# A change to a kernel

A Trainium2 kernel in raw Bass. Each change is traced through the code before it is run; then its result is given, and at the end why.

## The inputs

From the reference program:

~~~python
kernel_name = 'mk_adj_resnorm_d1_adj_256_247aac'
_drawn_inputs = setup_inputs
def setup_inputs(seed: int = 0):
    np.random.seed(seed)
    _w = jnp.asarray
    def _rec_inputs():
        import jax
        import jax.numpy as jnp
        _gk = jax.random.key(seed)
        x = -0.0005207 + 1.001 * jax.random.normal(jax.random.fold_in(_gk, 1), (8192, 256), jnp.float32)
        _w = (1.0 + jnp.arange(8192, dtype=jnp.float32)) ** -0.5
        _w = _w / _w.mean()
        _pij = jnp.clip(0.00390625 * _w[:, None] * _w[None, :], 0.0, 1.0)
        _a = jax.random.uniform(jax.random.fold_in(_gk, 2), (8192, 8192)) < _pij
        _af = _a.astype(jnp.float32)
        adj = _af
        return x, adj
    x, adj = _rec_inputs()
    def _L0_gnn_setup():
        import jax, jax.numpy as jnp
        import numpy as np
        N = 8192
        IN_DIM = 512
        HID = 256
        REL_DIM = 256
        key = jax.random.key(seed)
        ks = jax.random.split(key, 8)
        s = 1.0 / np.sqrt(IN_DIM)
        return {'relation': jax.random.normal(ks[0], (N, REL_DIM), dtype=jnp.float32), 'context': jax.random.normal(ks[1], (N, IN_DIM), dtype=jnp.float32), 'adj_tensor': jax.random.randint(ks[2], (N, N), 0, 2).astype(jnp.float32), 'W_common': jax.random.normal(ks[3], (HID, IN_DIM), dtype=jnp.float32) * s, 'w_left': jax.random.normal(ks[4], (HID,), dtype=jnp.float32) * (1.0 / np.sqrt(HID)), 'b_left': jax.random.normal(ks[5], (), dtype=jnp.float32) * 0.01, 'w_right': jax.random.normal(ks[6], (HID,), dtype=jnp.float32) * (1.0 / np.sqrt(HID)), 'b_right': jax.random.normal(ks[7], (), dtype=jnp.float32) * 0.01}
    _L0_gnn_all = _L0_gnn_setup()
    _L0_gnn_in = {k: v for k, v in _L0_gnn_all.items() if k in ('context', 'W_common', 'w_left', 'b_left', 'w_right', 'b_right', )}
    del _L0_gnn_all
    return {
        "x": x,
        "adj": adj,
        "L0_gnn_context": _L0_gnn_in["context"],
        "L0_gnn_W_common": _L0_gnn_in["W_common"],
        "L0_gnn_w_left": _L0_gnn_in["w_left"],
        "L0_gnn_b_left": _L0_gnn_in["b_left"],
        "L0_gnn_w_right": _L0_gnn_in["w_right"],
        "L0_gnn_b_right": _L0_gnn_in["b_right"],
    }
def setup_inputs(seed=0):
    import zlib
    import numpy as np
    out = dict(_drawn_inputs(seed))
    spreads = {}
    factors = {}
    for name, (base, spread) in spreads.items():
        noise = np.random.default_rng([zlib.crc32(name.encode()), seed]).standard_normal(out[name].shape)
        drawn = base * np.exp(spread * noise) if base else spread * noise
        out[name] = jnp.asarray(drawn.astype(out[name].dtype))
    for name, factor in factors.items():
        out[name] = (out[name] * factor).astype(out[name].dtype)
    return out
~~~

## The kernel

This version passes the check below. Parts that the changes do not touch are left out, as marked.

~~~python
import math
import concourse.bass as bass
from concourse import mybir
from contextlib import ExitStack
F32 = mybir.dt.float32
F16 = mybir.dt.float16
I32 = mybir.dt.int32
ALU = mybir.AluOpType
ACT = mybir.ActivationFunctionType
AX = mybir.AxisListType
def build(nc, x, adj, ctx_in, w_common, w_left, b_left, w_right, b_right, out):
    N, D = x.shape
    CIN = ctx_in.shape[1]
    HID = w_common.shape[0]
    P = 128
    Q = 4
    B = P // Q
    NQ = N // Q
    JB = NQ // B
    NS = N // B
    SG = P // B
    NG = N // P
    XW = D + 2
    NB = 4
    NY = 4
    CT = 8
    NCH = JB // CT
    XCH = [(0, 16), (16, 32), (32, 48), (48, 56), (56, 64)]
    NX = len(XCH)
    SW = 4
# ... lines 31 to 37 stand in the diff
    FSCALE = 2.0 ** 14
    PSCALE = 2.0 ** 15
# ... lines 40 to 46 stand in the diff
    GEN = 19
    stack = ExitStack()
    with stack:
        def sb(name, shape, dt=F32):
            return stack.enter_context(nc.sbuf_tensor(name, shape, dt))
        def sem(name):
            return stack.enter_context(nc.semaphore(name))
        X = sb("X", [P, JB, XW])
        T = sb("T", [P, 2, JB, P])
        xs2 = sb("xs2", [P, HB, D])
        strip = sb("strip", [P, NB, NQ])
        gw = sb("gw", [P, NQ])
        arow = sb("arow", [P, NS])
        ident = sb("ident", [P, P])
        ones = sb("ones", [B, P])
        R = sb("R", [P, Q, B])
        r = sb("r", [P, JB])
# ... lines 64 to 70 stand in the diff
        SS = sb("SS", [P, JB // SW])
        rT = sb("rT", [P, JB])
        wcol = sb("wcol", [P, 2, HID // P])
        bias = sb("bias", [P, 2])
        small = sb("small", [P, 80])
# ... lines 76 to 82 stand in the diff
        X16 = Xflat.bitcast(F16).rearrange("p (j w) -> p j w", w=2 * XW)
        T16 = T[:, :, :, :].rearrange("p b j m -> p (b j m)").bitcast(F16).rearrange(
            "p (b j m e) -> p b j m e", b=2, j=JB, e=2)
        word16 = word[:, :].bitcast(F16).rearrange("p (j e) -> p j e", e=2)
        Thalf = [T[:, o, :, :].rearrange("p j m -> p (j m)") for o in range(2)]
        CW = CT * CIN
        ctx_home = [Thalf[1][:, 0:CW], Thalf[1][:, CW:2 * CW], Thalf[0][:, 0:CW], Thalf[0][:, CW:2 * CW]]
        ctx_home += [Xflat[:, c * CW:(c + 1) * CW] for c in range(4)]
        cstage = [home.rearrange("p (t k) -> p t k", k=CIN) for home in ctx_home]
        xs1 = Thalf[1].rearrange("p (j d) -> p j d", d=D)
        W = strip[:, 3, 0:2 * CIN].rearrange("p (h k) -> p h k", h=2)
        wrep = strip[:, 3, 2 * CIN:2 * CIN + 4 * P].rearrange("p (c h m) -> p c h m", c=2, h=2)
        def xrows(j, n=1):
# ... lines 96 to 122 stand in the diff
        gw16 = gw[:, :].bitcast(F16)
        s_id = sem("identity_ready")
        s_one = sem("ones_ready")
        s_w = sem("weights_in")
        s_wc = sem("weight_vectors_in")
        s_b = sem("biases_in")
        s_ctx = [sem(f"context_in{s}") for s in range(NCH)]
        s_lc = sem("group_context_in")
        s_const = sem("selectors_ready")
# ... lines 132 to 138 stand in the diff
        s_wrep = sem("w_replicated")
        s_v = sem("v_ready")
        s_dot = sem("dots_done")
        s_lr = sem("right_ready")
        s_stat = sem("r_extremes_by_partition")
        s_bc = sem("maxima_transposed")
        s_dg = sem("maxima_on_diagonal")
        s_all = sem("maxima_on_all_partitions")
        s_amx = sem("maxima_copied")
        s_set = sem("vector_setup_steps")
# ... lines 149 to 154 stand in the diff
        s_Fx = sem("x_factors_ready")
        s_xh = sem("x_high_ready")
        s_xl = sem("x_low_ready")
        s_xf = sem("x_scaled_in_place")
        s_xp = sem("x_low_ready_by_pool")
        s_one_col = sem("ones_column_steps")
        s_adj = [sem(f"adj_in{b}") for b in range(NB)]
# ... lines 162 to 166 left out
        s_gen = sem("general_steps")
# ... lines 168 to 179 left out
        s_store = [sem(f"rows_stored{o}") for o in range(NY)]
        block = stack.enter_context(nc.Block())
        def strip_quarter(queue, n, q):
            queue.dma_start(strip[q * B:(q + 1) * B, n % NB, :],
                            adj[n * B:(n + 1) * B, q * NQ:(q + 1) * NQ]).then_inc(s_adj[n % NB], 16)
        def x_quarter(queue, c, q):
            j0, j1 = XCH[c]
            queue.dma_start(xrows(j0, j1 - j0)[q * B:(q + 1) * B, :, :],
                            x[q * NQ + j0 * B:q * NQ + j1 * B, :].rearrange("(j p) d -> p j d", p=B)).then_inc(s_x[c], 16)
        @block.sync
        def _(sp):
            def load_strip(n):
                for q in (0, 2, 1, 3):
                    strip_quarter(sp, n, q)
            def store(g):
                sp.wait_ge(s_out, g + 1)
                sp.dma_start(out[g * P:(g + 1) * P, :], y[:, g % NY, :]).then_inc(s_store[g % NY], 16)
            def load_xrow(g):
                if g >= 2:
                    sp.wait_ge(s_res, g - 1)
# ... lines 200 to 206 stand in the diff
            sp.dma_start(W, w_common.rearrange("(p h) k -> p h k", p=P)).then_inc(s_w, 16)
            for c, v in enumerate((w_right, w_left)):
                sp.dma_start(wcol[:, c, :], v.rearrange("(p h) -> p h", p=P)).then_inc(s_wc, 16)
            for c in range(2):
                load_context(c)
            load_left_rows(0)
            for c in range(2, NCH):
                load_context(c)
            for c, v in enumerate((b_right, b_left)):
                sp.dma_start(bias[:, c:c + 1], v.broadcast_to([P, 1])).then_inc(s_b, 16)
            sp.wait_ge(s_v, 2)
            for n in range(NB):
                for q in (0, 1):
# ... lines 220 to 236 stand in the diff
                    b = n // LW + 2
                    sp.wait_ge(s_ld, LB * b)
                    load_left_rows(b)
                if k == 2 and g >= 2:
                    load_xrow(g)
                if k == 2 and g >= 3:
                    store(g - 3)
            for g in range(NG - 3, NG):
                store(g)
            for o in range(NY):
                sp.wait_ge(s_store[o], 16 * (NG // NY))
        @block.gpsimd
        def _(pool):
# ... lines 250 to 267 stand in the diff
            for g in range(NG):
                o = g % NY
                pool.wait_ge(s_var, g + 1)
                nc.gpsimd.tensor_scalar(st(4, o), st(3, o), 1.0 / D, EPS, ALU.mult, ALU.add).then_inc(s_ve, 1)
                pool.wait_ge(s_ve, g + 1)
                nc.gpsimd.tensor_tensor(st(5, o), st(4, o), power, ALU.pow).then_inc(s_rstd, 1)
                pool.wait_ge(s_rstd, g + 1)
                nc.gpsimd.tensor_tensor(st(6, o), st(2, o), st(5, o), ALU.mult).then_inc(s_nmr, 1)
        @block.tensor
        def _(pe):
            pe.wait_ge(s_w, 16)
            pe.wait_ge(s_wrep, 1)
            for c, v in enumerate((ps[0], vl)):
                for h in range(2):
                    m = nc.tensor.matmul(v[:, 0:CIN], wrep[:, c, h, :], W[:, h, :], start=(h == 0), stop=(h == 1))
                m.then_inc(s_v, 1)
# ... lines 284 to 290 stand in the diff
            spread_left(0)
            pe.wait_ge(s_id, 2)
            pe.wait_ge(s_one, 2)
            pe.wait_ge(s_stat, 2)
            nc.tensor.transpose(pt[0:2, P:2 * P], mx2, ident[:, :]).then_inc(s_bc, 1)
            pe.wait_ge(s_dg, 1)
            nc.tensor.matmul(pt[:, 2 * P:2 * P + 2], ones[0:2, :], diag[0:2, 0:2], start=True, stop=True).then_inc(s_all, 1)
            pe.wait_ge(s_sc, 1)
            nc.tensor.transpose(pt[0:1, P:2 * P], ssx, ident[:, :]).then_inc(s_bc, 1)
            pe.wait_ge(s_dg, 2)
            nc.tensor.matmul(pt[:, 2 * P:2 * P + 1], ones[0:1, :], mxc[0:1, :], start=True, stop=True).then_inc(s_all, 1)
            pe.wait_ge(s_one_col, 2)
            for g in range(NG):
                o = g % 2
                pe.wait_ge(s_t, (g + 1) * SG)
                if g >= 2:
                    pe.wait_ge(s_y, g - 1)
                for i, jb in enumerate(order if g == 0 else range(JB)):
                    hi, lo = T16[:, o, jb, :, 1], T16[:, o, jb, :, 0]
                    if g == 0:
                        pe.wait_ge(s_xh, i + 1)
                    nc.tensor.matmul(ps[o][:, 0:D + 1], hi, X16[:, jb, 0:D + 1], start=(i == 0), stop=False)
                    nc.tensor.matmul(ps[o][:, 0:D + 1], lo, X16[:, jb, 0:D + 1], start=False, stop=False)
                    if g > 0:
                        m = nc.tensor.matmul(ps[o][:, 0:D + 1], hi, X16[:, jb, D + 2:2 * D + 3], start=False,
                                             stop=(i == JB - 1))
# ... lines 317 to 325 stand in the diff
                if g % LB == 1 and g // LB + 1 < NLB:
# ... lines 327 to 359 stand in the diff
                if not isinstance(turn, int) or turn > 0:
                    act.wait_ge(s_store[o], turn * 16)
                nc.scalar.activation(y[:, o, :], ps[o % 2][:, 0:D], ACT.Relu, scale=st(0, o)).then_inc(s_y, 1)
            def variance(g, o):
                act.wait_ge(s_res, g + 1)
                nc.scalar.activation(st(2, o), st(1, o), ACT.Copy, scale=-1.0 / D).then_inc(s_nm, 1)
                act.wait_ge(s_nm, g + 1)
                if not isinstance(g, int) or g >= 1:
                    act.wait_ge(s_var, g)
                nc.scalar.activation(junk_row, y[:, o, :], ACT.Square, bias=st(2, o),
                                     accum_out=st(3, o)).then_inc(s_var, 1)
            def normalise(g, o):
                act.wait_ge(s_nmr, g + 1)
                nc.scalar.activation(y[:, o, :], y[:, o, :], ACT.Identity, scale=st(5, o),
                                     bias=st(6, o)).then_inc(s_out, 1)
            def keep(n):
                s = strip[:, n % NB, :]
                act.wait_ge(s_adj[n % NB], 64 * (n // NB + 1))
                nc.scalar.activation(s, s, ACT.Relu, scale=KEEP).then_inc(s_m, 1)
            def exponentials(n, b):
                s = strip[:, b, :]
# ... lines 381 to 387 stand in the diff
                        o, turn = (u + 2) % NY, it - (1 if u < 2 else 0)
                        if late and k == 1:
                            quotient(it * NY + u - 2, o, turn)
                        if late and k == 2:
                            variance(it * NY + u - 2, o)
# ... lines 393 to 407 stand in the diff
                        quotient(g - 2, (g - 2) % NY, (g - 2) // NY)
                    if k == 0 and g >= 3:
# ... lines 410 to 418 stand in the diff
                variance(NG - 3, (NG - 3) % NY)
                normalise(NG - 3, (NG - 3) % NY)
            with act.Else():
                for c in range(NX):
                    square_sums(c)
                for j in order:
# ... lines 425 to 433 stand in the diff
                normalise(g, g % NY)
        @block.vector
        def _(dve):
            dve.wait_ge(s_wc, 32)
            for c in range(2):
                for h in range(2):
                    m = nc.vector.tensor_copy(wrep[:, c, h, :], wcol[:, c, h:h + 1].broadcast_to([P, P]))
            m.then_inc(s_wrep, 1)
            dve.wait_ge(s_id, 2)
            nc.vector.tensor_reduce(R[:, 0, :], ident[:, :].rearrange("p (q i) -> p i q", q=Q), AX.X,
                                    ALU.add).then_inc(s_const, 1)
            nc.vector.tensor_reduce(S4, ident[:, :].rearrange("p (q i) -> p q i", q=Q), AX.X, ALU.add).then_inc(s_const, 1)
            dve.wait_ge(s_const, 1)
            nc.vector.tensor_copy(R[:, 1:Q, :], R[:, 0:1, :].broadcast_to([P, Q - 1, B])).then_inc(s_const, 1)
            def left_dot(b, q, rows, junk):
                nc.vector.scalar_tensor_tensor(out=junk, in0=rows[:, q, :], scalar=1.0, in1=vl[:, :], op0=ALU.mult,
                                               op1=ALU.mult, accum_out=l4[:, q:q + 1]).then_inc(s_ld, 1)
            def left_by_strip(b):
                dve.wait_ge(s_ld, b * LB + LB)
                nc.vector.tensor_tensor(L[:, :, :], l4.rearrange("p (g c) -> p g c", c=1).broadcast_to([P, LB, SG]),
                                        S4.rearrange("p (c s) -> p c s", c=1).broadcast_to([P, LB, SG]),
                                        ALU.mult).then_inc(s_lm, 1)
            dve.wait_ge(s_v, 1)
            for c in range(NCH):
                dve.wait_ge(s_ctx[c], 16)
                for t in range(CT):
                    j = c * CT + t
                    if j >= 4:
                        dve.wait_ge(s_dot, j - 3)
                    k = j % 4
                    nc.vector.scalar_tensor_tensor(out=tab[:, k * CIN:(k + 1) * CIN], in0=cstage[c][:, t, :], scalar=1.0,
                                                   in1=ps[0][:, 0:CIN], op0=ALU.mult, op1=ALU.mult,
                                                   accum_out=r[:, j:j + 1]).then_inc(s_dot, 1)
                if c == 2:
                    dve.wait_ge(s_dot, (c + 1) * CT)
# ... lines 469 to 540 stand in the diff
                dve.wait_ge(s_bc, 2)
                nc.vector.tensor_reduce(mxc[0:1, :], pt[0:1, P:2 * P], AX.X, ALU.max).then_inc(s_dg, 1)
                dve.wait_ge(s_all, 2)
                nc.vector.tensor_scalar(half, pt[:, 2 * P:2 * P + 1].bitcast(I32), 24, None,
                                        ALU.logical_shift_right).then_inc(s_sc, 1)
                dve.wait_ge(s_sc, 2)
                nc.vector.tensor_scalar(pe2.bitcast(I32), half, 64, None, ALU.add).then_inc(s_sc, 1)
                nc.vector.tensor_scalar(sc.bitcast(I32), half, -1, 204, ALU.mult, ALU.add).then_inc(s_sc, 1)
                dve.wait_ge(s_sc, 3)
                nc.vector.tensor_scalar(pe2.bitcast(I32), pe2.bitcast(I32), 23, None,
                                        ALU.logical_shift_left).then_inc(s_sc, 1)
                dve.wait_ge(s_sc, 4)
                nc.vector.tensor_scalar(sc.bitcast(I32), sc.bitcast(I32), 23, None,
                                        ALU.logical_shift_left).then_inc(s_sc, 1)
                dve.wait_ge(s_sc, 6)
                nc.vector.tensor_scalar(Fx[:, :], F[:, :], sc, None, ALU.mult).then_inc(s_Fx, 1)
            def low_part(j):
# ... lines 558 to 593 stand in the diff
                nc.vector.scalar_tensor_tensor(out=s, in0=tab[:, :], scalar=arow[:, n:n + 1], in1=s, op0=ALU.max,
                                               op1=ALU.min).then_inc(s_p, 1)
            def general_weights(n, b, use):
                s = strip[:, b, :]
                s16 = s.bitcast(F16).rearrange("p (c e) -> p c e", e=2)
                hi = gw16[:, 0:NQ]
                an = arow[:, n:n + 1] if isinstance(n, int) else arow[:, bass.ds(n, 1)]
# ... lines 601 to 606 left out
                chain(nc.vector.scalar_tensor_tensor(out=s, in0=s, scalar=0.0, in1=tab[:, :], op0=ALU.is_le,
                                                     op1=ALU.max))
                chain(nc.vector.tensor_reduce(mnq, s, AX.X, ALU.min))
                for q in range(Q):
                    chain(nc.vector.tensor_copy(c4[0:B, q:q + 1], mnq[q * B:(q + 1) * B, :]))
                chain(nc.vector.tensor_reduce(m1[0:B, :], c4[0:B, :], AX.X, ALU.min))
                for q in range(Q):
                    chain(nc.vector.tensor_copy(mn[q * B:(q + 1) * B, :], m1[0:B, :]))
                chain(nc.vector.scalar_tensor_tensor(out=mnq, in0=mn, scalar=-BIG, in1=an, op0=ALU.mult, op1=ALU.add))
                chain(nc.vector.scalar_tensor_tensor(out=mn, in0=mnq, scalar=SLOPE, in1=mnq, op0=ALU.mult, op1=ALU.max))
                chain(nc.vector.tensor_scalar(nmax, mn, FLOOR, -1.0, ALU.max, ALU.mult))
                chain(nc.vector.tensor_tensor(nb1, an, nmax, ALU.add))
                nc.vector.scalar_tensor_tensor(out=nb2, in0=an, scalar=SLOPE, in1=nmax, op0=ALU.mult,
                                               op1=ALU.add).then_inc(s_z, 1)
                dve.wait_ge(s_m, n + 1)
                dve.wait_ge(s_wrel, n + 1)
                chain(nc.vector.tensor_tensor(s, s, gw[:, :], ALU.max))
                chain(nc.vector.tensor_scalar(hi, s, PSCALE, None, ALU.mult))
                chain(nc.vector.scalar_tensor_tensor(out=s, in0=s, scalar=PSCALE, in1=hi, op0=ALU.mult,
                                                     op1=ALU.subtract))
# ... lines 627 to 629 left out
            def transposed(n, b, g, o, k):
                if k == 0 and (not isinstance(g, int) or g >= 2):
                    dve.wait_ge(s_mm, g - 1)
                dve.wait_ge(s_p, n + 1)
                nc.vector.transpose(T[:, o, :, k * B:(k + 1) * B],
                                    strip[:, b, :].rearrange("p (j i) -> p j i", i=B)).then_inc(s_t, 1)
            def reciprocal(g, o):
                dve.wait_ge(s_mm, g + 1)
                nc.vector.reciprocal(st(0, o), ps[o % 2][:, D:D + 1]).then_inc(s_rd, 1)
            def residual(g, o, turn):
                dve.wait_ge(s_y, g + 1)
                dve.wait_ge(s_xr[o % 2], turn * 16)
                nc.vector.scalar_tensor_tensor(out=y[:, o, :], in0=y[:, o, :], scalar=pe2, in1=xrow[:, o % 2, :],
                                               op0=ALU.mult, op1=ALU.add, accum_out=st(1, o)).then_inc(s_res, 1)
# ... lines 644 to 648 left out
            def general_steps(it, more=True):
                for u in range(NY):
                    g = it * NY + u
                    for k in range(SG):
                        general_weights(g * SG + k, k % NB, it * (NY * SG // NB) + (u * SG + k) // NB + 1)
                        transposed(g * SG + k, k % NB, g, u % 2, k)
# ... lines 655 to 687 stand in the diff
                general_steps(1)
                with dve.Fori(2, NG // NY - 1) as it:
                    general_steps(it)
                general_steps(NG // NY - 1, more=False)
            for g in range(NG - 2, NG):
                for k in range(2):
                    finish(g, g % NY, g // 2 + 1, k)
# ... lines 695 to 714 left out
~~~

## The check

Each version is built for the chip and then run in the instruction-level simulator with its race detector on. The run must end, and the outputs must be finite and agree with the reference within bounds. A version can fail by a data race, a semaphore race, a deadlock, NaN or inf, wrong values, a read of memory that it has not written, or a refusal by the build. The simulator fills memory that was never written with NaN and refuses most reads of bytes that still belong to an earlier tile. The race detector takes semaphore waits and drains, with what follows from them, as order. Queue order serves between TensorE's matmuls and transposes, except in the row-tile case below; on another engine it does not order a compute instruction's write after an earlier compute instruction's read, whatever the distance. It also counts as data races, when nothing orders them, two engines on one PSUM bank and 32-partition quadrant, reads included; two matmuls from different row tiles of one tiling mode into one bank and quadrant; and two Pool instructions in which different Q7 cores both read or both write the same 16 partitions, the cores being counted from each operand's start partition. A wait on an engine's compute instruction covers its earlier compute instructions. Most reads of SBUF or PSUM bytes last written under another tensor's name are refused, padding included.

## Change 1, to the kernel above

~~~diff
--- before.py
+++ after.py
@@ -31,7 +31,7 @@
     LB = 4
     NLB = NG // LB
     LW = LB * SG
-    NPL = 28
+    NPL = 12
     NHI = 2
     HB = JB // 2
     WSCALE = 2.0 ** 10
@@ -40,7 +40,6 @@
     KEEP = 2.0 ** 126
     BIG = 2.0 ** 100
     SPREAD = 10.0
-    FAR = 25.0
     SLOPE = 0.2
     EPS = 1e-5
     FLOOR = -1e28
@@ -64,7 +63,6 @@
         E = sb("E", [P, JB + LW])
         Et = sb("Et", [P, JB + LW])
         word = sb("word", [P, JB + LW])
-        gen = sb("gen", [P, JB + LW])
         L = sb("L", [P, LB, SG])
         F = sb("F", [P, JB])
         Fx = sb("Fx", [P, JB])
@@ -76,7 +74,7 @@
         y = xs2[:, 0:NY, :]
         xrow = xs2[:, NY:NY + 2, :]
         junk_row = xs2[:, NY + 2, :]
-        lctx0 = gw[:, :].rearrange("p (g k) -> p g k", k=CIN)
+        lctx01 = gw[:, :].rearrange("p (g k) -> p g k", k=CIN)
         lctx = xs2[:, 8:16, :].rearrange("p j d -> p (j d)").rearrange("p (g k) -> p g k", k=CIN)
         ljunk = xs2[:, 16:20, :].rearrange("p j d -> p (j d)").rearrange("p (b k) -> p b k", k=CIN)
         Xflat = X[:, :, :].rearrange("p j w -> p (j w)")
@@ -96,27 +94,25 @@
             half = xs2 if j < HB else xs1
             rows = half[:, j % HB:j % HB + n, :]
             return rows if n > 1 else rows.rearrange("p j d -> p (j d)")
-        order = []
-        for i in range(NPL // 4):
-            order += list(range(4 * i, 4 * i + 4))
-            order += list(range(NPL + i * (JB - NPL) * 4 // NPL, NPL + (i + 1) * (JB - NPL) * 4 // NPL))
+        order = list(range(JB - 1, -1, -1))
         when = {j: i for i, j in enumerate(order)}
         mx2, ssx = small[:, 0:2], small[:, 2:3]
-        rmin = small[:, 3:4]
         amx = small[:, 4:7]
-        spread, flag, flagf, fast, gscale, cap = (small[:, c:c + 1] for c in range(8, 14))
+        cap, flag, zero, warm = (small[:, c:c + 1] for c in range(8, 12))
         pe2, sc = small[:, 14:15], small[:, 15:16]
         half = small[:, 16:17].bitcast(I32)
         power = small[:, 17:18]
         mnq, m1, mn, nmax, c4 = small[:, 18:19], small[:, 19:20], small[:, 20:21], small[:, 21:22], small[:, 22:26]
         nb1, nb2 = small[:, 26:27], small[:, 27:28]
         mxc, diag = small[0:3, 28:29], small[0:3, 29:32]
-        c1, c2 = small[:, 64:65], small[:, 65:66]
+        c1, c2, bsum = small[:, 64:65], small[:, 65:66], small[:, 74:75]
         l4, S4 = small[:, 66:70], small[:, 70:74]
         lw = slice(JB, JB + LW)
         def st(c, o):
             return small[:, 32 + 8 * o + c:33 + 8 * o + c]
-        ps = [stack.enter_context(nc.psum_tensor(f"ps{i}", [P, 512], F32)) for i in range(2)]
+        psum2 = stack.enter_context(nc.psum_tensor("ps", [P, 2, 512], F32))
+        ps = [psum2[:, i, :] for i in range(2)]
+        square_junk = psum2[:, :, :].rearrange("p b k -> p (b k)")
         pt = stack.enter_context(nc.psum_tensor("pt", [P, 512], F32))
         vl = stack.enter_context(nc.psum_tensor("vl", [P, CIN], F32))
         tab = stack.enter_context(nc.psum_tensor("tab", [P, NQ], F32))
@@ -132,7 +128,8 @@
         s_ld = sem("left_dots_done")
         s_lm = sem("left_by_strip_ready")
         s_lb = sem("left_on_all_quadrants")
-        s_la = sem("left_exponent_steps")
+        s_la = sem("left_read")
+        s_lx = sem("left_exponent_ready")
         s_le = sem("left_exponentials_ready")
         s_lw = sem("left_word_steps")
         s_x = [sem(f"x_in{c}") for c in range(NX)]
@@ -149,6 +146,7 @@
         s_arg = sem("exponents_ready")
         s_exp = sem("exponentials_ready")
         s_word = sem("word_steps")
+        s_gt = sem("general_table_steps")
         s_tab = sem("tables_ready")
         s_ss = sem("x_square_sums")
         s_sc = sem("x_scale_steps")
@@ -200,7 +198,7 @@
                 sp.dma_start(xrow[:, g % 2, :], x[g * P:(g + 1) * P, :]).then_inc(s_xr[g % 2], 16)
             def load_left_rows(b):
                 rows = ctx_in[b * LB * P:(b + 1) * LB * P, :].rearrange("(g p) k -> p g k", p=P)
-                sp.dma_start(lctx0 if b == 0 else lctx, rows).then_inc(s_lc, 16)
+                sp.dma_start(lctx01 if b < 2 else lctx, rows).then_inc(s_lc, 16)
             def load_context(c):
                 sp.dma_start(cstage[c], ctx_in.rearrange("(p j) k -> p j k", p=P)[:, c * CT:(c + 1) * CT, :]).then_inc(
                     s_ctx[c], 16)
@@ -220,17 +218,18 @@
                     strip_quarter(sp, n, q)
             sp.wait_ge(s_dot, 2 * CT)
             for c in range(NX):
-                for q in (0, 1):
+                for q in (0, 2, 1, 3):
                     x_quarter(sp, c, q)
+            sp.wait_ge(s_ld, LB)
+            load_left_rows(1)
             for n in range(NS):
                 g, k = divmod(n, SG)
                 if n + NB < NS:
                     sp.wait_ge(s_t, n + 1)
                     load_strip(n + NB)
-                if n == NB - 1:
+                if n == 2 * NB - 1:
                     sp.wait_ge(s_xl, JB - NPL)
                     sp.wait_ge(s_xp, NPL)
-                    load_left_rows(1)
                     for h in range(2):
                         load_xrow(h)
                 if n % LW == 12 and n // LW + 2 < NLB:
@@ -250,18 +249,20 @@
             nc.gpsimd.memset(ident[:, :], 0.0).then_inc(s_id, 1)
             nc.gpsimd.memset(ones[:, :], 1.0).then_inc(s_one, 1)
             nc.gpsimd.memset(power, -0.5).then_inc(s_one, 1)
+            nc.gpsimd.memset(zero, 0.0).then_inc(s_one, 1)
             pool.wait_ge(s_id, 1)
             nc.gpsimd.affine_select(out=ident[:, :], in_=ident[:, :], compare_op=ALU.not_equal, fill=1.0, base=0,
                                     pattern=[[-1, P]], channel_multiplier=1).then_inc(s_id, 1)
             pool.wait_ge(s_Fx, 1)
+            pool.wait_ge(s_xl, JB - NPL)
             XB = 4
-            for j in range(0, NPL, XB):
+            for j in range(NPL - XB, -1, -XB):
                 rows = xrows(j, XB)
-                pool.wait_ge(s_xh, when[j + XB - 1] + 1)
+                pool.wait_ge(s_xh, when[j] + 1)
                 nc.gpsimd.tensor_tensor(rows, rows,
                                         Fx[:, j:j + XB].rearrange("p (j c) -> p j c", c=1).broadcast_to([P, XB, D]),
                                         ALU.mult).then_inc(s_xf, 1)
-                pool.wait_ge(s_xf, j // XB + 1)
+                pool.wait_ge(s_xf, (NPL - j) // XB)
                 nc.gpsimd.tensor_tensor(X16[:, j:j + XB, D + 2:2 * D + 2], rows, X16[:, j:j + XB, 0:D],
                                         ALU.subtract).then_inc(s_xp, XB)
             pool.wait_ge(s_one, 2)
@@ -284,7 +285,7 @@
             def spread_left(b):
                 pe.wait_ge(s_lm, b + 1)
                 if b >= 2:
-                    pe.wait_ge(s_la, 3 * (b - 1))
+                    pe.wait_ge(s_la, b - 1)
                 nc.tensor.matmul(pt[:, 0:LW], R[:, :, :].rearrange("p q i -> p (q i)"),
                                  L[:, :, :].rearrange("p g s -> p (g s)"), start=True, stop=True).then_inc(s_lb, 1)
             pe.wait_ge(s_const, 3)
@@ -317,9 +318,9 @@
                 if g == 0:
                     for i, jb in enumerate(order):
                         if jb < NPL:
-                            pe.wait_ge(s_xp, jb + 1)
+                            pe.wait_ge(s_xp, NPL - jb)
                         else:
-                            pe.wait_ge(s_xl, jb - NPL + 1)
+                            pe.wait_ge(s_xl, when[jb] + 1)
                         m = nc.tensor.matmul(ps[o][:, 0:D + 1], T16[:, o, jb, :, 1], X16[:, jb, D + 2:2 * D + 3],
                                              start=False, stop=(i == JB - 1))
                 m.then_inc(s_mm, 1)
@@ -327,33 +328,31 @@
                     spread_left(g // LB + 1)
         @block.scalar
         def _(act):
-            act.wait_ge(s_ctx[NCH - 3], 16)
+            act.wait_ge(s_one, 3)
+            nc.scalar.activation(warm, zero, ACT.Exp)
+            act.wait_ge(s_ctx[NCH - 2], 16)
             act.wait_ge(s_v, 2)
             for n in range(NB):
                 for q in (2, 3):
                     strip_quarter(nc.scalar, n, q)
-            act.wait_ge(s_dot, 2 * CT)
-            for c in range(NX):
-                for q in (2, 3):
-                    x_quarter(nc.scalar, c, q)
+            act.wait_ge(s_arg, 2)
+            nc.scalar.activation(E[:, :], E[:, :], ACT.Exp, scale=1.0 - SLOPE).then_inc(s_exp, 1)
             act.wait_ge(s_arg, 3)
-            nc.scalar.activation(E[:, :], E[:, :], ACT.Exp, scale=1.0 - SLOPE).then_inc(s_exp, 1)
-            act.wait_ge(s_arg, 4)
             nc.scalar.activation(F[:, :], F[:, :], ACT.Exp).then_inc(s_exp, 1)
-            act.wait_ge(s_set, 4)
+            act.wait_ge(s_set, 2)
             general = act.value_load(flag.bitcast(I32)[0:1, 0:1])
             def square_sums(c):
                 act.wait_ge(s_x[c], 64)
                 for j in range(XCH[c][0], XCH[c][1], SW):
                     if j >= SW:
                         act.wait_ge(s_ss, j // SW)
-                    nc.scalar.activation(gw[:, 0:SW * D], xrows(j, SW).rearrange("p j d -> p (j d)"), ACT.Square,
+                    nc.scalar.activation(square_junk, xrows(j, SW).rearrange("p j d -> p (j d)"), ACT.Square,
                                          accum_out=SS[:, j // SW:j // SW + 1]).then_inc(s_ss, 1)
             def high_part(j):
                 act.wait_ge(s_Fx, 1)
                 nc.scalar.activation(X16[:, j, 0:D], xrows(j), ACT.Copy, scale=Fx[:, j:j + 1]).then_inc(s_xh, 1)
             def left_exponentials(b):
-                act.wait_ge(s_la, b * 3)
+                act.wait_ge(s_lx, b)
                 nc.scalar.activation(E[:, lw], E[:, lw], ACT.Exp, scale=1.0 - SLOPE).then_inc(s_le, 1)
             def quotient(g, o, turn):
                 act.wait_ge(s_rd, g + 1)
@@ -381,7 +380,7 @@
                 act.wait_ge(s_z, n + 1)
                 nc.scalar.activation(gw[:, :], s, ACT.Exp, bias=nb2, scale=-SLOPE * BIG).then_inc(s_wrel, 1)
                 nc.scalar.activation(s, s, ACT.Exp, bias=nb1, scale=-BIG).then_inc(s_m, 1)
-            def general_steps(it, more=True):
+            def general_steps(it):
                 for u in range(NY):
                     for k in range(SG):
                         late = not isinstance(it, int) or it * NY + u >= 2
@@ -393,15 +392,11 @@
                         if late and k == 3:
                             normalise(it * NY + u - 2, o)
                         exponentials((it * NY + u) * SG + k, k % NB)
-                        if more and u * SG + k == 13:
-                            left_exponentials(it + 1)
             with act.If(general == 0):
                 for n in range(NB):
                     keep(n)
                 for c in range(NX):
                     square_sums(c)
-                for j in order[0:JB // 2]:
-                    high_part(j)
                 for n in range(NB, NS):
                     g, k = divmod(n, SG)
                     if k == 3 and g >= 2:
@@ -410,9 +405,12 @@
                         variance(g - 3, (g - 3) % NY)
                     if k == 1 and g >= 3:
                         normalise(g - 3, (g - 3) % NY)
+                    if n < 2 * NB:
+                        for j in order[(n - NB) * 13:(n - NB + 1) * 13]:
+                            high_part(j)
                     keep(n)
-                    if n < 2 * NB:
-                        for j in order[JB // 2 + (n - NB) * 8:JB // 2 + (n - NB + 1) * 8]:
+                    if n == 2 * NB - 1:
+                        for j in order[NB * 13:JB]:
                             high_part(j)
                     if n % LW == 0:
                         left_exponentials(n // LW)
@@ -425,9 +423,8 @@
                     high_part(j)
                 general_steps(0)
                 general_steps(1)
-                with act.Fori(2, NG // NY - 1) as it:
+                with act.Fori(2, NG // NY) as it:
                     general_steps(it)
-                general_steps(NG // NY - 1, more=False)
             for g in range(NG - 2, NG):
                 quotient(g, g % NY, g // NY)
                 variance(g, g % NY)
@@ -469,72 +466,69 @@
                     dve.wait_ge(s_v, 2)
                     dve.wait_ge(s_lc, 16)
                     for q in range(LB):
-                        left_dot(0, q, lctx0, tab[:, q * CIN:(q + 1) * CIN])
+                        left_dot(0, q, lctx01, tab[:, q * CIN:(q + 1) * CIN])
                     dve.wait_ge(s_const, 3)
                     left_by_strip(0)
             rmax, nrmin = amx[:, 0:1], amx[:, 1:2]
+            dve.wait_ge(s_b, 32)
+            nc.vector.tensor_tensor(bsum, bias[:, 0:1], bias[:, 1:2], ALU.add).then_inc(s_set, 1)
             dve.wait_ge(s_dot, JB)
-            dve.wait_ge(s_b, 32)
-            nc.vector.tensor_scalar(r[:, :], r[:, :], bias[:, 0:1], None, ALU.add).then_inc(s_lr, 1)
-            dve.wait_ge(s_lr, 1)
+            nc.vector.tensor_reduce(mx2[:, 0:1], r[:, :], AX.X, ALU.max).then_inc(s_stat, 1)
+            nc.vector.tensor_reduce(mx2[:, 1:2], r[:, :], AX.X, ALU.min, negate=True).then_inc(s_stat, 1)
             nc.vector.transpose(rT[:, :].rearrange("p (c h) -> p h c", h=NHI),
                                 r[:, :].rearrange("p (h c) -> p h c", h=NHI)).then_inc(s_lr, 1)
-            nc.vector.tensor_reduce(rmin, r[:, :], AX.X, ALU.min).then_inc(s_set, 1)
-            nc.vector.tensor_reduce(mx2[:, 0:1], r[:, :], AX.X, ALU.max).then_inc(s_stat, 1)
-            dve.wait_ge(s_set, 1)
-            nc.vector.tensor_scalar(mx2[:, 1:2], rmin, -1.0, None, ALU.mult).then_inc(s_stat, 1)
             dve.wait_ge(s_bc, 1)
-            nc.vector.tensor_reduce(mxc[0:2, :], pt[0:2, P:2 * P], AX.X, ALU.max).then_inc(s_set, 1)
-            dve.wait_ge(s_set, 2)
+            nc.vector.tensor_reduce(mxc[0:2, :], pt[0:2, P:2 * P], AX.X, ALU.max).then_inc(s_amx, 1)
+            dve.wait_ge(s_amx, 1)
             nc.vector.tensor_scalar(diag[0:2, 0:2], ident[0:2, 0:2], mxc[0:2, :], None, ALU.mult).then_inc(s_dg, 1)
             dve.wait_ge(s_all, 1)
             nc.vector.tensor_copy(amx[:, 0:2], pt[:, 2 * P:2 * P + 2]).then_inc(s_amx, 1)
-            dve.wait_ge(s_amx, 1)
-            nc.vector.tensor_tensor(spread, rmax, nrmin, ALU.add).then_inc(s_set, 1)
-            nc.vector.tensor_tensor(c1, bias[:, 1:2], nrmin, ALU.subtract).then_inc(s_amx, 1)
-            nc.vector.tensor_tensor(c2, bias[:, 1:2], rmax, ALU.add).then_inc(s_amx, 1)
+            dve.wait_ge(s_amx, 2)
+            dve.wait_ge(s_set, 1)
+            nc.vector.tensor_tensor(c1, bsum, nrmin, ALU.subtract).then_inc(s_amx, 1)
+            nc.vector.scalar_tensor_tensor(out=cap, in0=rmax, scalar=-1.0, in1=nrmin, op0=ALU.mult,
+                                           op1=ALU.subtract).then_inc(s_amx, 1)
             nc.vector.tensor_scalar(E[:, 0:JB], r[:, :], nrmin, -1.0, ALU.add, ALU.mult).then_inc(s_arg, 1)
-            dve.wait_ge(s_set, 3)
-            nc.vector.tensor_scalar(flag.bitcast(I32), spread, SPREAD, None, ALU.is_gt).then_inc(s_set, 1)
-            nc.vector.tensor_scalar(cap, spread, -1.0, -FAR, ALU.mult, ALU.max).then_inc(s_set, 1)
-            nc.vector.tensor_scalar(flagf, spread, SPREAD, None, ALU.is_gt).then_inc(s_set, 1)
-            dve.wait_ge(s_amx, 3)
+            dve.wait_ge(s_amx, 4)
             dve.wait_ge(s_lb, 1)
-            nc.vector.tensor_scalar(E[:, lw], pt[:, 0:LW], c1, 0.0, ALU.add, ALU.min).then_inc(s_arg, 1)
-            dve.wait_ge(s_set, 5)
-            dve.wait_ge(s_arg, 2)
-            nc.vector.tensor_scalar(E[:, :], E[:, :], cap, None, ALU.max).then_inc(s_arg, 1)
-            dve.wait_ge(s_set, 6)
-            nc.vector.tensor_scalar(fast, flagf, -1.0, 1.0, ALU.mult, ALU.add).then_inc(s_set, 1)
-            nc.vector.tensor_scalar(gscale, flagf, -1.0 / BIG, None, ALU.mult).then_inc(s_set, 1)
-            dve.wait_ge(s_set, 7)
-            dve.wait_ge(s_lr, 2)
-            nc.vector.tensor_scalar(F[:, :], rT[:, :], rmax, fast, ALU.subtract, ALU.mult).then_inc(s_arg, 1)
-            dve.wait_ge(s_set, 8)
-            nc.vector.tensor_scalar(gen[:, 0:JB], r[:, :], rmax, gscale, ALU.subtract, ALU.mult).then_inc(s_word, 1)
-            nc.vector.tensor_scalar(gen[:, lw], pt[:, 0:LW], c2, flagf, ALU.add, ALU.mult).then_inc(s_word, 1)
+            nc.vector.tensor_scalar(E[:, lw], pt[:, 0:LW], c1, 0.0, ALU.add, ALU.min).then_inc(s_amx, 1)
+            dve.wait_ge(s_amx, 5)
+            nc.vector.tensor_scalar(E[:, lw], E[:, lw], cap, None, ALU.max).then_inc(s_arg, 1)
+            dve.wait_ge(s_lr, 1)
+            nc.vector.tensor_scalar(F[:, :], rT[:, :], rmax, None, ALU.subtract).then_inc(s_arg, 1)
+            nc.vector.tensor_scalar(flag.bitcast(I32), cap, -SPREAD, None, ALU.is_lt).then_inc(s_set, 1)
+            nc.vector.tensor_tensor(c2, bsum, rmax, ALU.add).then_inc(s_amx, 1)
             dve.wait_ge(s_exp, 1)
             nc.vector.tensor_scalar(Et[:, :].bitcast(I32), E[:, :].bitcast(I32), -8192, None,
                                     ALU.bitwise_and).then_inc(s_word, 1)
-            dve.wait_ge(s_word, 3)
+            dve.wait_ge(s_word, 1)
             nc.vector.tensor_tensor(E[:, :], E[:, :], Et[:, :], ALU.subtract).then_inc(s_word, 1)
             nc.vector.tensor_scalar(word16[:, :, 1], Et[:, :], WSCALE, None, ALU.mult).then_inc(s_word, 1)
+            dve.wait_ge(s_word, 2)
+            nc.vector.tensor_scalar(word16[:, :, 0], E[:, :], WSCALE, None, ALU.mult).then_inc(s_word, 1)
             dve.wait_ge(s_word, 4)
-            nc.vector.tensor_scalar(word16[:, :, 0], E[:, :], WSCALE, None, ALU.mult).then_inc(s_word, 1)
-            dve.wait_ge(s_word, 6)
-            nc.vector.scalar_tensor_tensor(out=word[:, :], in0=word[:, :], scalar=fast, in1=gen[:, :],
-                                           op0=ALU.mult, op1=ALU.add).then_inc(s_word, 1)
-            dve.wait_ge(s_word, 7)
-            nc.vector.transpose(tab[:, :].rearrange("p (c j) -> p j c", c=B),
-                                word[:, 0:JB].rearrange("p (j c) -> p j c", c=1).broadcast_to([P, JB, B])).then_inc(s_tab, 1)
+            def table():
+                nc.vector.transpose(tab[:, :].rearrange("p (c j) -> p j c", c=B),
+                                    word[:, 0:JB].rearrange("p (j c) -> p j c", c=1).broadcast_to([P, JB, B])).then_inc(
+                    s_tab, 1)
+            table()
             nc.vector.tensor_copy(arow[:, 0:LW], word[:, lw]).then_inc(s_tab, 1)
+            dve.wait_ge(s_tab, 2)
+            dve.wait_ge(s_set, 2)
             dve.wait_ge(s_exp, 2)
-            nc.vector.tensor_scalar(X16[:, :, D], F[:, :], FSCALE, None, ALU.mult).then_inc(s_one_col, 1)
-            dve.wait_ge(s_one_col, 1)
-            nc.vector.scalar_tensor_tensor(out=X16[:, :, 2 * D + 2], in0=F[:, :], scalar=FSCALE, in1=X16[:, :, D],
-                                           op0=ALU.mult, op1=ALU.subtract).then_inc(s_one_col, 1)
-            dve.wait_ge(s_tab, 2)
             general = dve.value_load(flag.bitcast(I32)[0:1, 0:1])
+            def one_columns():
+                nc.vector.tensor_scalar(X16[:, :, D], F[:, :], FSCALE, None, ALU.mult).then_inc(s_one_col, 1)
+                dve.wait_ge(s_one_col, 1)
+                nc.vector.scalar_tensor_tensor(out=X16[:, :, 2 * D + 2], in0=F[:, :], scalar=FSCALE, in1=X16[:, :, D],
+                                               op0=ALU.mult, op1=ALU.subtract).then_inc(s_one_col, 1)
+            def second_left_dots():
+                dve.wait_ge(s_lc, 32)
+                for q in range(LB):
+                    left_dot(1, q, lctx01, Xflat[:, q % 2 * CIN:(q % 2 + 1) * CIN])
+                    if q < LB - 1:
+                        dve.wait_ge(s_ld, LB + q)
+                left_by_strip(1)
             def x_factors():
                 dve.wait_ge(s_ss, JB // SW)
                 nc.vector.tensor_reduce(ssx, SS[:, :], AX.X, ALU.max).then_inc(s_sc, 1)
@@ -558,36 +552,49 @@
                 dve.wait_ge(s_xh, when[j] + 1)
                 nc.vector.scalar_tensor_tensor(out=X16[:, j, D + 2:2 * D + 2], in0=xrows(j), scalar=Fx[:, j:j + 1],
                                                in1=X16[:, j, 0:D], op0=ALU.mult, op1=ALU.subtract).then_inc(s_xl, 1)
-            def left_step(b, k):
+            def general_tables():
+                nc.vector.memset(F[:, :], 1.0).then_inc(s_gt, 1)
+                nc.vector.tensor_scalar(word[:, 0:JB], r[:, :], rmax, -1.0 / BIG, ALU.subtract, ALU.mult).then_inc(s_gt, 1)
+                dve.wait_ge(s_amx, 6)
+                nc.vector.tensor_scalar(arow[:, 0:LW], pt[:, 0:LW], c2, None, ALU.add).then_inc(s_gt, 1)
+                dve.wait_ge(s_gt, 3)
+                table()
+                dve.wait_ge(s_tab, 3)
+            def left_step(b, k, fast=True):
+                if not fast and isinstance(b, int) and b == 1 and k <= 11:
+                    return
                 if 7 <= k < 7 + LB:
                     q = k - 7
                     if q == 0:
                         dve.wait_ge(s_lc, (b + 1) * 16)
                     dve.wait_ge(s_ld, b * LB + q - 1)
-                    left_dot(b, q, lctx, ljunk[:, q % 2, :])
+                    left_dot(b, q, lctx01 if isinstance(b, int) and b == 1 else lctx, ljunk[:, q % 2, :])
                 if k == 11:
                     left_by_strip(b)
                 if k == 13:
                     dve.wait_ge(s_lb, b + 1)
-                    nc.vector.tensor_scalar(E[:, lw], pt[:, 0:LW], c1, 0.0, ALU.add, ALU.min).then_inc(s_la, 1)
-                    nc.vector.tensor_scalar(gen[:, lw], pt[:, 0:LW], c2, flagf, ALU.add, ALU.mult).then_inc(s_la, 1)
-                    dve.wait_ge(s_la, b * 3 - 1)
-                    nc.vector.tensor_scalar(E[:, lw], E[:, lw], cap, None, ALU.max).then_inc(s_la, 1)
-                if k == 14:
+                    if fast:
+                        nc.vector.tensor_scalar(E[:, lw], pt[:, 0:LW], c1, 0.0, ALU.add, ALU.min).then_inc(s_la, 1)
+                        dve.wait_ge(s_la, b)
+                        nc.vector.tensor_scalar(E[:, lw], E[:, lw], cap, None, ALU.max).then_inc(s_lx, 1)
+                    else:
+                        a = arow[:, b * LW:(b + 1) * LW] if isinstance(b, int) else arow[:, bass.ds(b * LW, LW)]
+                        nc.vector.tensor_scalar(a, pt[:, 0:LW], c2, None, ALU.add).then_inc(s_la, 1)
+                if k == 14 and fast:
                     dve.wait_ge(s_le, b)
                     nc.vector.tensor_scalar(Et[:, lw].bitcast(I32), E[:, lw].bitcast(I32), -8192, None,
                                             ALU.bitwise_and).then_inc(s_lw, 1)
-                    dve.wait_ge(s_lw, b * 5 - 4)
+                    dve.wait_ge(s_lw, b * 4 - 3)
                     nc.vector.tensor_tensor(E[:, lw], E[:, lw], Et[:, lw], ALU.subtract).then_inc(s_lw, 1)
-                    nc.vector.tensor_scalar(word16[:, lw, 1], Et[:, lw], WSCALE, None, ALU.mult).then_inc(s_lw, 1)
-                    dve.wait_ge(s_lw, b * 5 - 3)
-                    nc.vector.tensor_scalar(word16[:, lw, 0], E[:, lw], WSCALE, None, ALU.mult).then_inc(s_lw, 1)
-                    dve.wait_ge(s_lw, b * 5 - 1)
-                    a = arow[:, b * LW:(b + 1) * LW] if isinstance(b, int) else arow[:, bass.ds(b * LW, LW)]
-                    nc.vector.scalar_tensor_tensor(out=a, in0=word[:, lw], scalar=fast, in1=gen[:, lw],
-                                                   op0=ALU.mult, op1=ALU.add).then_inc(s_lw, 1)
+                    a16 = arow[:, b * LW:(b + 1) * LW].bitcast(F16).rearrange("p (j e) -> p j e", e=2)
+                    nc.vector.tensor_scalar(a16[:, :, 1], Et[:, lw], WSCALE, None, ALU.mult).then_inc(s_lw, 1)
+                    dve.wait_ge(s_lw, b * 4 - 2)
+                    nc.vector.tensor_scalar(a16[:, :, 0], E[:, lw], WSCALE, None, ALU.mult).then_inc(s_lw, 1)
                 if k == 15:
-                    dve.wait_ge(s_lw, b * 5)
+                    if fast:
+                        dve.wait_ge(s_lw, b * 4)
+                    else:
+                        dve.wait_ge(s_la, b)
             def masked(n):
                 s = strip[:, n % NB, :]
                 dve.wait_ge(s_m, n + 1)
@@ -655,33 +662,38 @@
                         if not isinstance(it, int) or g >= 2:
                             finish(g - 2, (u + 2) % NY, it * (NY // 2) + u // 2, k)
                         if more:
-                            left_step(it + 1, u * SG + k)
+                            left_step(it + 1, u * SG + k, False)
             with dve.If(general == 0):
                 masked(0)
                 for n in range(NS):
                     g, k = divmod(n, SG)
                     if n % LW == LW - 1 and n + 1 < NS:
                         left_step(n // LW + 1, n % LW)
-                    if n + 1 < NS and not SG - 1 <= n < 2 * SG - 1:
+                    if n + 1 < NS and not SG - 1 <= n < 2 * SG:
                         masked(n + 1)
                     if n == SG:
+                        one_columns()
                         x_factors()
                         dve.wait_ge(s_Fx, 1)
-                        part = (JB - NPL) // SG
                         for i in range(SG):
-                            for j in range(NPL + i * part, NPL + (i + 1) * part):
+                            for j in order[i * 13:(i + 1) * 13]:
                                 low_part(j)
                             masked(n + i)
                         dve.wait_ge(s_xl, JB - NPL)
                     transposed(n, n % NB, g, g % 2, k)
+                    if n == 2 * SG - 1:
+                        masked(n + 1)
                     if n // LW + 1 < NLB and n % LW < LW - 1:
                         left_step(n // LW + 1, n % LW)
                     if g >= 2:
                         finish(g - 2, (g - 2) % NY, g // 2, k)
             with dve.Else():
+                second_left_dots()
+                general_tables()
+                one_columns()
                 x_factors()
                 dve.wait_ge(s_Fx, 1)
-                for j in range(NPL, JB):
+                for j in order[0:JB - NPL]:
                     low_part(j)
                 dve.wait_ge(s_xl, JB - NPL)
                 general_steps(0)
~~~

### Trace

**Step 1. Hunks in order.**
- NPL goes from 28 to 12. FAR and `gen` are removed.
- `lctx0` becomes `lctx01` (gw), used for blocks 0 and 1.
- `order` is now 63..0.
- Columns of `small` are renamed: cap 8, flag 9, zero 10, warm 11, bsum 74.
- `ps` becomes two views of one two-bank tensor, and `square_junk` covers both.
- `s_lx` and `s_gt` are new, and `s_la` counts one per block.
- SP issues all x quarters, then left rows 1 after `s_ld` 4. The xrow loads move to n == 7.
- Pool adds `zero`, runs 8, 4, 0 and waits for `s_xl` 52.
- PE changes its `s_la` and low-part waits.
- ACT adds a warm Exp, changes the `s_arg`/`s_set` waits and moves the high parts.
- DVE has a new setup chain, split tables, `one_columns`, new left steps, reordered masks and the Else preamble.

**Step 2. DVE setup chain.** Is each count right?
- `bsum` makes `s_set` 1.
- `mxc` makes `s_amx` 1 and the amx copy 2. After waits for 2 and `s_set` 1, `c1` makes 3 and `cap` 4.
- After wait 4, `E[:, lw]` makes 5. After wait 5, the max makes `s_arg` 2, and F makes `s_arg` 3.
- `flag` makes `s_set` 2.
- ACT waits for `s_arg` 2, `s_arg` 3 and `s_set` 2, so all are reachable.
- The left part of E gets `s_arg` 1 earlier on the same engine and is covered.
- `r` no longer carries b_right. `c1 = bsum - nrmin` is b_l + b_r + rmin, the same number as before. F and the left part of E use only differences of r.
- `cap` is -rmax - nrmin = rmin - rmax, and `flag` is cap < -10.
- `negate=True` on the min reduce is taken to negate the result. The Trainium skill does not say. If so, column 1 is -rmin, and the max over partitions gives nrmin.
- r is nearly a unit normal, so its spread over 8192 draws is near 8 and the fast branch runs.

**Step 3. Word steps.**
- The and makes `s_word` 1; wait 1; subtract 2, high half 3; wait 2; low half 4; wait 4; `table()`.
- Every read after write has a wait. `s_tab` 2 covers tab and arow.
- The smallest E is about exp(-6.4)·1024, near 1.7, so the fp16 halves stay normal.

**Step 4. `square_junk` in both ps banks.** Could ACT meet DVE reading ps[0] in the dots, or PE?
- `dve.wait_ge(s_dot, JB)` stands before every `s_arg` increment, and ACT waits for those. The v matmuls precede the dots.
- The next PE write to ps[0] sits behind `pe.wait_ge(s_xh, i + 1)`, which ACT raises after all square sums. ps[1] follows later.
- Shape: 4·256 = 1024 = 2·512 fp32, a 4-byte write, which is legal for ScalarE by the Trainium skill's PSUM page.
- Successive writes to the junk are ordered by `act.wait_ge(s_ss, j // SW)`.
- PSUM totals 2+1+1+4 = 8 banks, as before.

**Step 5. gw as the home of left rows 1.**
- SP issues after `s_ld` 4, when all four block-0 reads are complete and `s_lc` is already 16. Only one transfer is in flight on `s_lc`.
- The old gw writer, `square_sums`, now writes elsewhere. On the fast branch nothing else touches gw.
- Block 1 dots at n = 7..10 wait for `s_lc` 32.
- Their junk is xs2 rows 16..19. Those were read by low parts 16..19 on DVE, and `dve.wait_ge(s_xl, JB - NPL)` at n = 4 closes it.
- l4 is rewritten after `s_lb` 1, which follows `s_lm` 1, so the earlier read is finished.

**Step 6. High and low parts by hand.**
- ACT does n = 4: `order[0:13]` (63..51), keep(4); n = 5: `[13:26]`; n = 6: `[26:39]`; n = 7: `[39:52]`, keep(7), then `[52:64]` (11..0).
- DVE at n = 4 does four slices of 13, with masked(4..7) between them. Slice i needs `s_xh` 13(i+1), then `s_m` 5+i. Both follow in ACT's order with no cycle.
- keep(7) needs strip 7, issued at `s_t` 4. transposed(3) is already done.
- 4·13 = 52 = JB - NPL.
- Pool: j = 8 waits for `s_xh` when[8]+1 = 56, `s_xf` 1, and `s_xp` becomes 4; j = 4 waits for 60, `s_xf` 2; j = 0 waits for 64, `s_xf` 3, and `s_xp` becomes 12.
- PE: jb = 11 needs `s_xp` 1, jb = 8 needs 4, jb = 7 needs 5, jb = 0 needs 12. Each value implies the right chunk. For jb ≥ 12, when[jb]+1 matches the DVE order.

**Step 7. Overwrites of x homes.** T[1] is first written by transposed(4), after `s_xl` 52. Rows 32..63 belong wholly to DVE, and every low part has waited for its high part. xrow is rows 4 and 5, loaded at SP n = 7 after `s_xl` 52 and `s_xp` 12. lctx rows 8..15 are loaded at n = 12. y is written only after group 0's matmuls, which needed `s_xp` 12.

**Step 8. Can SP at n = 7 stall the rest?** It waits for `s_t` 8, which needs strips already sent. Pool needs the high parts after keep(7), whose strip is loaded. xrow is wanted only by residual(0), in group 2.

**Step 9. Mask order.** masked(0..3) come before n = 3; 4..7 are inside n = 4. n = 3..7 skip the usual call, n = 7 does masked(8) after transposed(7), and n = 8 does masked(9). None is missed or doubled.

**Step 10. one_columns.** It moves to n = 4 and needs `s_exp` 2, already waited for. PE's order is `s_sc` 1, `s_dg` 2, `s_one_col` 2, `s_t` 4. DVE raises each without waiting on a group.

**Step 11. Left steps, b = 1.**
- n = 11 makes `s_lm` 2.
- n = 13: `s_lb` 2, the read makes `s_la` 1, wait, the max makes `s_lx` 1.
- ACT at n = 16 waits for `s_lx` 1 and raises `s_le` 1. keep(16) needs strip 16, sent at `s_t` 13, and DVE waits at n = 14.
- `s_lw` goes 1, 2, 3, 4 with waits 1, 2 and 4 (4b-3, 4b-2, 4b). b = 15 ends at 60.
- spread_left(2) waits for `s_la` 1, the read of pt.
- arow halves are written before masked(16), after wait 4 at the head of n = 15.

**Step 12. pt bank.** The DVE read of `pt[:, 0:LW]` follows `s_lb` 1 and `s_all` 1. PE's next pt write waits for `s_sc` 1, later on DVE.

**Step 13. Warm and Else.** `zero` is the third `s_one` increment, and ACT waits for 3. In Else, the junk pairs in X wait 4, 5, 6, then `s_ld` 8 before `one_columns`. `s_gt` 3 and `s_tab` 3 are reachable. `arow` with `bass.ds` is a form used before. Some lines of the general branch are left out.

**Step 14. Weighing.** No fault was followed to a failure. The riskiest new access is ACT's junk write over both ps banks, closed by `s_dot` JB behind `s_arg` on one side and `s_xh` on the other. What remains is the meaning of `negate` and the two-bank ACT write. The forecast is that the version passes.

Verdict before the run: it passes the check (chance of passing: 85 in 100).

### Result

The version passed the check. It also gave the right result on a Trainium2 chip.

## Why change 1 passed

A near version failed with a data race:

~~~text
PsumBankConflict: PSUM bank conflict (core 0): DVE READ(pt) and the earlier PE WRITE(pt) both use PSUM bank 2, partitions 0-31, and nothing orders them: the earlier instruction is PE instruction #10 and engine DVE is only synchronized with PE instructions through #9.
Prior Instruction I-2077 :  PE Matmult wait:S[left_by_strip_ready]>=2 out=[dt.float32@pt_set+16:[[512, 128], [1, 16]]] in=[dt.float32@L_set:[[16, 128], [1, 16]], dt.float32@R_set:[[128, 128], [1, 128]]] start_tensor_calc=True stop_tensor_calc=True tile_size=(128, 128) tile_position=(0, 0)  update:S[left_on_all_quadrants]++1
[cut]
~~~

From that version to this one (the hunks that bear on the fault; 3 others are left out):

~~~diff
--- before.py
+++ after.py
@@ -287,6 +287,5 @@
                 if b >= 2:
                     pe.wait_ge(s_la, b - 1)
-                o = LW if b == 1 else 0
-                nc.tensor.matmul(pt[:, o:o + LW], R[:, :, :].rearrange("p q i -> p (q i)"),
+                nc.tensor.matmul(pt[:, 0:LW], R[:, :, :].rearrange("p q i -> p (q i)"),
                                  L[:, :, :].rearrange("p g s -> p (g s)"), start=True, stop=True).then_inc(s_lb, 1)
             pe.wait_ge(s_const, 3)
@@ -302,5 +301,4 @@
             pe.wait_ge(s_dg, 2)
             nc.tensor.matmul(pt[:, 2 * P:2 * P + 1], ones[0:1, :], mxc[0:1, :], start=True, stop=True).then_inc(s_all, 1)
-            spread_left(1)
             pe.wait_ge(s_one_col, 2)
             for g in range(NG):
@@ -327,5 +325,5 @@
                                              start=False, stop=(i == JB - 1))
                 m.then_inc(s_mm, 1)
-                if g % LB == 1 and 2 <= g // LB + 1 < NLB:
+                if g % LB == 1 and g // LB + 1 < NLB:
                     spread_left(g // LB + 1)
         @block.scalar
@@ -677,5 +673,4 @@
                         masked(n + 1)
                     if n == SG:
-                        second_left_dots()
                         one_columns()
                         x_factors()
~~~

The easiest place to break is bank sharing in `pt`. `spread_left` writes it, while DVE reads the x maximum with `nc.vector.tensor_scalar(half, pt[:, 2 * P:2 * P + 1]...` after `dve.wait_ge(s_all, 2)`.

The near version ran `spread_left(1)` right after the matmul that raises `s_all` to 2, and called `second_left_dots()` before `x_factors()`. `s_lm` was therefore already on its way to 2, and nothing held the spread until DVE had read `half`. Its own columns `pt[:, o:o + LW]` did not help, since the message counts by bank and partitions.

Counting PE instructions gives four for v, spread 0, then transpose, matmul, transpose, matmul: #9 raises `s_all` to 2 and #10 is the spread. The DVE read is likely `half`; the message does not name it.

Here `if g % LB == 1 and g // LB + 1 < NLB:` issues spread 1 only after group 1's matmuls, behind `pe.wait_ge(s_t, (g + 1) * SG)`, which is 8. DVE raises `s_t` past 4 only after `x_factors`, and on the fast branch `s_lm` 2 comes only at n = 11. The bank rule stands in the check, the message and the Trainium skill's PSUM page.

The trace in hindsight. Steps 11 and 12 came nearest but closed only `spread_left(2)` and the early `pt` reads. The order of `spread_left(1)` after the `half` read was never traced, so the pass was forecast without its main risk.

Step 3: "the fp16 halves stay normal" is false for low halves. At 1.7 the mask leaves a remainder anywhere below 2^-10, and some fall under 2^-14.

Step 8: "wanted only by residual(0)" is false: SP loads two rows there, and `residual` reads `xrow` for every g.

Step 2 guessed at `negate=True` and step 14 left the two-bank ACT write open; the simulator and chip runs support both for this kernel. Step 13 rested partly on left-out lines; the general branch is likely not run on these inputs.

To carry over. When a small matmul into a shared PSUM bank is moved earlier, list every other engine's access to that bank and quadrant, read or write, whatever the columns, and find what orders each access before or after the matmul's write.
